# A change to a kernel

A Trainium2 kernel in raw Bass. Each change is traced through the code before it is run; then its result is given, and at the end why.

## The inputs

From the reference program:

~~~python
kernel_name = 'mk_pixart_seq_d4_seqx_r4_d05e4d'
~~~

The reference program's inputs, by name, type and shape:

~~~text
x: float32 [2, 1024, 256]
ctx_1024: float32 [2, 64, 256]
cond_1024: float32 [2, 256]
L0_xcond_Wq: float32 [256, 256]
L0_xcond_bq: float32 [256]
L0_xcond_Wkv: float32 [256, 512]
L0_xcond_bkv: float32 [512]
L0_xcond_Wp: float32 [256, 256]
L0_xcond_bp: float32 [256]
L0_xcond_Wss_q: float32 [256, 512]
L0_xcond_bss_q: float32 [512]
L0_xcond_Wss_kv: float32 [256, 512]
L0_xcond_bss_kv: float32 [512]
L1_xcond_ln_gamma: float32 [256]
L1_xcond_ln_beta: float32 [256]
L1_xcond_Wq: float32 [256, 256]
L1_xcond_Wk: float32 [256, 256]
L1_xcond_Wv: float32 [256, 256]
L1_xcond_router_W: float32 [768, 3]
L1_xcond_router_b: float32 [3]
L1_xcond_e_w1: float32 [3, 768, 512]
L1_xcond_e_b1: float32 [3, 512]
L1_xcond_e_w2: float32 [3, 512, 256]
L1_xcond_e_b2: float32 [3, 256]
L1_xcond_gate_w1: float32 [768, 256]
L1_xcond_gate_b1: float32 [256]
L1_xcond_gate_w2: float32 [256, 256]
L1_xcond_gate_b2: float32 [256]
L1_xcond_out_w: float32 [256, 256]
L1_xcond_out_b: float32 [256]
L2_xcond_W_mod: float32 [256, 1536]
L2_xcond_b_mod: float32 [1536]
L2_xcond_W_qkv: float32 [256, 768]
L2_xcond_b_qkv: float32 [768]
L2_xcond_W_proj: float32 [256, 256]
L2_xcond_b_proj: float32 [256]
L2_xcond_W_qc: float32 [256, 256]
L2_xcond_b_qc: float32 [256]
L2_xcond_W_kvc: float32 [256, 512]
L2_xcond_b_kvc: float32 [512]
L2_xcond_W_cproj: float32 [256, 256]
L2_xcond_b_cproj: float32 [256]
L2_xcond_W_mlp1: float32 [256, 1024]
L2_xcond_b_mlp1: float32 [1024]
L2_xcond_W_mlp2: float32 [1024, 256]
L2_xcond_b_mlp2: float32 [256]
L3_xcond_w_ada: float32 [256, 2304]
L3_xcond_b_ada: float32 [2304]
L3_xcond_w_qkv: float32 [256, 768]
L3_xcond_b_qkv: float32 [768]
L3_xcond_w_so: float32 [256, 256]
L3_xcond_b_so: float32 [256]
L3_xcond_w_q: float32 [256, 256]
L3_xcond_b_q: float32 [256]
L3_xcond_w_kv: float32 [256, 512]
L3_xcond_b_kv: float32 [512]
L3_xcond_w_co: float32 [256, 256]
L3_xcond_b_co: float32 [256]
L3_xcond_w_m1: float32 [256, 2048]
L3_xcond_b_m1: float32 [2048]
L3_xcond_w_m2: float32 [1024, 256]
L3_xcond_b_m2: float32 [256]
~~~

## The kernel

This version passes the check below. Parts that the changes do not touch are left out, as marked.

~~~python
from contextlib import ExitStack
import numpy as np
import concourse.bass as bass
import concourse.mybir as mybir
F32 = mybir.dt.float32
F32R = mybir.dt.float32r
ALU = mybir.AluOpType
ACT = mybir.ActivationFunctionType
X = mybir.AxisListType.X
P = 128
D = 256
KC = D // P
B = 2
L = 1024
T = L // P
NB = 2
TB = T // NB
BLK = TB * P
H = 16
HD = D // H
HC = P // HD
S = 64
# ... lines 23 to 27 left out
NC_HID = HID // P
TOPK = 16
VS = HD + 1
QK_SCALE = float(HD) ** -0.5
L1_SCALE = float(D) ** -0.5
EPS5, EPS6 = 1e-5, 1e-6
LOWEST = -3.4028234663852886e38
M_SC_Q, M_SH_Q, M_SC_KV, M_SH_KV = 0, 2, 4, 6
M_SH_A, M_SC_A, M_G_A, M_SH_M, M_SC_M, M_G_M = 8, 10, 12, 14, 16, 18
M3_SH_SA, M3_SC_SA, M3_G_SA, M3_SH_CA, M3_SC_CA, M3_G_CA, M3_SH_ML, M3_SC_ML, M3_G_ML = range(20, 38, 2)
# ... lines 38 to 45 left out
C_BQ3, C_BK3, C_BQ3C, C_BK3C, C_BM13 = 94, 96, 98, 100, 102
C_COND, C_B2 = 118, 122
N_COL = 128
N_LN, N_Q, N_RES = 8, 3, 8
N_HT = 2 * N_LN + 2
NP = H // 2
N_RING = 2 + H * T + NP
# ... lines 53 to 59 left out
N_UNIT = T * KC
N_CU = NB * KC
# ... lines 62 to 64 left out
N_ROW = 8
R_G_A, R_G_SA, R_G_CA, R_BP0, R_B_A, R_BCP, R_B_SA, R_B_CA = range(N_ROW)
# ... lines 67 to 73 left out
def build(nc, out, g):
    es = ExitStack()
    with es:
# ... lines 77 to 91 left out
        ident = keep("ident", [P, P])
# ... lines 93 to 118 left out
        hT = keep("hT", [P, NB, KC, BLK])
# ... lines 120 to 135 left out
        RA = region(40 * 1024 + 64)
        RC1 = region(34 * 1024)
        RC2 = region(24 * 1024)
        RF = region(48 * 1024)
# ... lines 140 to 152 left out
        (wproj, wqc, wcp, wm1, wm2, wqkv3, wso, wq3, wco), e1 = weights(RC1, [
            ("wproj", [P, KC, D]), ("wqc", [P, KC, D]), ("wcp", [P, KC, D]), ("wm1", [P, KC, HID]),
            ("wm2", [P, NC_HID, D]), ("wqkv3", [P, KC, 3 * D]), ("wso", [P, KC, D]), ("wq3", [P, KC, D]),
            ("wco", [P, KC, D])])
# ... lines 157 to 177 left out
        qT = at("qT", [P, NB, KC, BLK], F32, RF + 8 * K1)
        oT = at("oT", [P, NB, KC, BLK], F32, RF + 8 * K1)
        ring = at("ring", [P, 4, BLK], F32, RF + 16 * K1)
        kblk = at("kblk", [P, KC, HC, S], F32, RF + 16 * K1)
# ... lines 182 to 219 left out
        hs = at("hs", [P, NB, 2, KC, BLK], F32R, RF + 24 * K1)
# ... lines 221 to 230 left out
        taken = at("taken", [P, 2, H * S], F32, RA + 16 * K1)
        prob3 = at("prob3", [P, 3, H * S], F32, RA + 24 * K1)
        v3 = at("v3", [P, T, H, 32], F32, RA)
        kp3 = at("kp3", [P, NB, 2, KC, BLK], F32, RA + 16 * K1)
        ps = es.enter_context(nc.psum_tensor("ps", [P, 8, 512], F32))
# ... lines 236 to 243 left out
        ln_turned, hT_ready = sem("ln_turned"), sem("hT_ready")
        q_done, qT_ready = sem("q_done"), sem("qT_ready")
        kblk_ready, kpair_ready, cm_ready, cm_read, cm_turned, maxT_ready, cs_ready, cs_exp, csum_done, cpv_done, co_ready = (sem(n) for n in (
            "kblk_ready", "kpair_ready", "cm_ready", "cm_read", "cm_turned", "maxT_ready", "cs_ready", "cs_exp", "csum_done", "cpv_done", "co_ready"))
        ts_ready, ts_read, top_marked, top_sub, top_exp, top_ready, tp_turned, tpT_ready, tpv_done, to_ready, to_turned, toT_ready = (sem(n) for n in (
# ... lines 249 to 262 left out
        h2_done, h2_ready, w22_done = sem("h2_done"), sem("h2_ready"), sem("w22_done")
# ... lines 264 to 266 left out
        v_done, v_ready, v2_clear = sem("v_done"), sem("v_ready"), sem("v2_clear")
        ring_ready, ring_read, hi_ready, lo_ready, full_done, full_ready = (sem(n) for n in (
# ... lines 269 to 271 left out
        w_split, hs_lo, h2_lo = sem("w_split"), sem("hs_lo"), sem("h2_lo")
# ... lines 273 to 276 left out
        wt_ready, wt_read, wm_turned, maxW_ready, ws_ready, wp_exp, wpv_done, wo_ready = (sem(n) for n in (
# ... lines 278 to 382 left out
        def _(pe):
# ... lines 384 to 492 left out
            for b in range(B):
                v_ctx, kw = v_ctx2[:, b, :, :, :], kw2[:, b, :, :]
                def keep_busy(bank, times):
                    for _ in range(times):
                        pe.matmul(ps[:, bank, :], filler[:, 0:P], filler[:, :], start=True, stop=True)
                def ln(i, k, bank=None, b=b):
                    bank = 4 * k if bank is None else bank
                    for t in range(TB):
                        pe.wait_ge(xhat_ready, b * 2 * N_LN * TB + (2 * i + k) * TB + t + 1)
                        for c in range(KC):
                            ins = pe.transpose(ps[:, bank + c, t * P:(t + 1) * P], xhat[:, TB * k + t, c * P:(c + 1) * P], ident[:, :])
                    ins.then_inc(ln_turned, 1)
                def query(i, k, ln_i, w, bank=None, b=b):
                    bank = 4 * k + 2 if bank is None else bank
                    linear(bank, w, 0, hT[:, k], (hT_ready, b * 2 * N_HT + 2 * (ln_i + k))).then_inc(q_done, 1)
                    linear(bank + 1, w, 1, hT[:, k]).then_inc(q_done, 1)
                def residual(i, k, bank=None, whole=False):
                    bank = 4 * k if bank is None else bank
                    for c in range(KC):
                        if not whole or c == 0:
                            pe.wait_ge(yT_ready, b * 12 + 2 * (2 * YT_ORDER[i] + k) + (KC if whole else c + 1))
                        for t in range(TB):
                            turned = yT7[:, c, :] if (i, k) == (7, 1) else yT[:, k, c, :]
                            ins = pe.transpose(ps[:, bank + t // 2, t % 2 * D + c * P:t % 2 * D + (c + 1) * P],
                                               turned[:, t * P:(t + 1) * P], ident[:, :])
                            if c == KC - 1 and t % 2:
                                ins.then_inc(y_turned, 1)
                def projection(row, k, w, src, bank, sources):
                    column = row_of[:, N_ROW * b + row:N_ROW * b + row + 1].broadcast_to([64, P])
                    for j in range(TB // 2):
                        if j == 0 and sources[0] is not None:
                            pe.wait_ge(*sources[0])
                        pe.matmul(ps[:, bank + j, :], column, row_hl[:, :].unsqueeze(1).broadcast_to([64, 2, D]), start=True, stop=False)
                    for c in range(KC):
                        if sources[c + 1] is not None:
                            pe.wait_ge(*sources[c + 1])
                        for t in range(TB):
                            ins = pe.matmul(ps[:, bank + t // 2, t % 2 * D:(t % 2 + 1) * D], src[:, k, c, t * P:(t + 1) * P], w[:, c, :],
                                            start=False, stop=c == KC - 1 and t % 2 == 1)
                            if c == KC - 1 and t % 2:
                                ins.then_inc(y_turned, 1)
                def context_attention(i, norm, col, wq, step, w):
                    t0, h0, u0 = b * T + T // 2 * i, b * 2 * NB + NB * i, b * 2 * N_CU + N_CU * i
# ... lines 536 to 565 left out
                    def sums(u):
                        bank = (4, 6, 4, 0)[u]
                        pe.wait_ge(cs_exp, 2 * (u0 + u) + 2)
                        if u == 0:
                            pe.wait_ge(cm_read, t0 + T // 2)
                        if u == 2:
                            pe.wait_ge(co_ready, u0 + 1)
# ... lines 573 to 579 left out
                        ins.then_inc(cpv_done, 1)
                    led = i == 0 and b > 0
# ... lines 582 to 588 stand in the diff
                        if i == 0:
                            pe.wait_ge(set_act, 7)
                        ln(norm, 1)
                    pe.wait_ge(qT_ready, b * 2 * N_Q + 2 * i + 1)
                    pe.wait_ge(kpair_ready, b * 2 + i + 1)
                    if led:
                        linear(6, wq, 0, hT[:, 1], (hT_ready, b * 2 * N_HT + 2 * (col + 1))).then_inc(q_done, 1)
                        pe.wait_ge(x_final, b * NB)
                        token_scores(0)
                    else:
                        token_scores(0)
                        linear(6, wq, 0, hT[:, 1], (hT_ready, b * 2 * N_HT + 2 * (col + 1))).then_inc(q_done, 1)
                        token_scores(1)
                    linear(7, wq, 1, hT[:, 1]).then_inc(q_done, 1)
# ... lines 603 to 605 left out
                    pe.wait_ge(qT_ready, b * 2 * N_Q + 2 * i + 2)
# ... lines 607 to 619 left out
                    sums(3)
                    values(3)
# ... lines 622 to 627 stand in the diff
                n0, j0 = b * 2 * MC, b * 2 * E
                def evidence_scores(k):
                    pe.wait_ge(hT_ready, b * 2 * N_HT + 2 * (2 + k + 1))
                    if k == 1:
                        pe.wait_ge(hs1_hi, b * NB + NB)
                    for t in range(TB):
                        for c in range(KC):
                            ins = pe.matmul(ps[:, 3 + k, t * (S + E):(t + 1) * (S + E)], hT[:, k, c, t * P:(t + 1) * P], kw[:, c, :],
# ... lines 636 to 789 left out
                linear(0, wqk2, 0, hT[:, 0]).then_inc(full_done, 1)
                residual(1, 1)
                pe.wait_ge(v_ready, b * NB + 1)
                linear(2, wqk2, KC, hT[:, 0]).then_inc(full_done, 1)
# ... lines 794 to 804 left out
                def take_key():
                    n = keys[0]
                    keys[0] += 1
                    if n >= 3:
# ... lines 809 to 817 stand in the diff
                    r = slice(64 * e, 64 * e + 3 * HD)
                    bank = take()
                    for half in range(2):
                        ins = pe.matmul(ps[:, bank + half, :], qx[r, p % 4, t * P:(t + 1) * P], kx[r, p % 4, half * 512:(half + 1) * 512],
                                        start=True, stop=True)
                    ins.then_inc(ring_ready, 1)
                def turn_maxima(p):
                    bank = take_key()
                    pe.wait_ge(mt_ready, b * NP + p + 1)
                    pe.transpose(ps[0:4 * T, bank, 0:P], mhl[:, p % 2, :, :, :].rearrange("p e i t -> p (e i t)").bitcast(F32), ident[:, :]).then_inc(st_ready, 1)
# ... lines 828 to 846 left out
                def finish(p):
                    bank = take()
                    pe.wait_ge(acc_read, b * NP + p + 1)
                    for j in range(TB):
                        ins = pe.transpose(ps[:, bank, j * P:(j + 1) * P], accS[:, p % 2, j * P:(j + 1) * P], ident[:, :])
                    ins.then_inc(ring_ready, 1)
# ... lines 853 to 863 stand in the diff
                    if m == 2 * T:
                        pe.wait_ge(gates_ready, b + 1)
                    if n >= 0:
                        if n == 0:
                            pe.wait_ge(fill_ld, b * 64 + 64)
# ... lines 869 to 878 stand in the diff
                        query_scores(q, at_m)
                    if m < 4:
                        full_step(m + 4)
# ... lines 882 to 900 left out
                for k in range(NB):
                    pe.wait_ge(ring_read, b * N_RING + N_RING)
                    for c in range(KC):
                        for t in range(TB):
                            ins = pe.transpose(ps[:, 4 * k + c, t * P:(t + 1) * P], xhat[:, TB * k + t, c * P:(c + 1) * P], ident[:, :])
# ... lines 906 to 908 left out
                h0 = b * 2 * N_HT + 12
                projection(R_B_A, 0, wproj, hT, 2, (None, (hT_ready, h0 + 1), (hT_ready, h0 + 2)))
                projection(R_B_A, 1, wproj, hT, 6, (None, (hT_ready, h0 + 3), (hT_ready, h0 + 4)))
# ... lines 912 to 927 stand in the diff
                            ins = pe.matmul(ps[:, 4 + 2 * k + j, :], w2s[:, wp, m, j * P:(j + 1) * P], gelus[sp][:, m % 4, :],
# ... lines 929 to 938 stand in the diff
                        if m >= 2:
                            pe.wait_ge(h2_lo, n0 + n - 1)
# ... lines 941 to 943 left out
                        if k == 1 and m == 4:
                            residual(4, 0, bank=4, whole=True)
                        if k == 1 and m == 7:
                            ln(5, 0, bank=4)
                u0 = b * N_UNIT
                def window_linear(k, m):
                    linear(4 * k + m, wqkv3, m, hT[:, k], (hT_ready, b * 2 * N_HT + 2 * (12 + k)) if m == 0 else None).then_inc(qk3_done, 1)
# ... lines 951 to 958 left out
                def window_tokens(u, part):
# ... lines 960 to 962 left out
                    if part == 1:
                        pe.wait_ge(wt_half, u0 + u + 1)
# ... lines 965 to 981 left out
                def window_scores(u):
# ... lines 983 to 986 left out
                    else:
                        pe.wait_ge(wp_exp, u0 + u)
# ... lines 989 to 998 left out
                def window_values(u):
                    t, c = u // KC, u % KC
                    pe.wait_ge(wp_exp, u0 + u + 1)
                    if u == 0:
                        pe.wait_ge(v3_clear, b + 1)
                    if u >= 2:
                        pe.wait_ge(wo_ready, u0 + u - 1)
                    for part in range(2):
                        for odd in range(2):
                            for j in range(4):
                                h = 2 * j + odd
                                lhsT = v3[:, t, HC * c + h, :] if part == 0 else ones_win[:, odd, :]
# ... lines 1011 to 1016 stand in the diff
                window_linear(0, 2)
# ... lines 1018 to 1036 left out
                window_tokens(8, 1)
                for u in range(N_UNIT):
# ... lines 1039 to 1068 stand in the diff
                        pe.wait_ge(toT_ready, t0 + t)
                    for half in range(2):
# ... lines 1071 to 1077 stand in the diff
                    for j in range(HC):
                        ins = pe.matmul(ps[:, 3, 64 * j:64 * (j + 1)], probT[:, t % 2, j, :], vx[:, j, :], start=True, stop=True)
                    ins.then_inc(tpv_done, 1)
                def top_turn_outputs(t):
                    pe.wait_ge(to_ready, t0 + t + 1)
                    for c in range(KC):
                        ins = pe.transpose(ps[:, 2, c * P:(c + 1) * P], o_tok[:, t % 2, c * P:(c + 1) * P], ident[:, :])
# ... lines 1085 to 1109 left out
                def down(n):
# ... lines 1111 to 1116 left out
                    for j in range(KC):
                        cols = slice(j * P, (j + 1) * P)
                        for i, (w, part) in enumerate(((hi[:, cols], prod_hi), (w3b_lo[:, m, cols], prod_hi), (hi[:, cols], prod_lo))):
# ... lines 1120 to 1131 stand in the diff
                        keep_busy(5, 4)
# ... lines 1133 to 1141 stand in the diff
                top_scores(6)
                top_turn(4)
                top_values(4)
                top_scores(7)
                top_turn_outputs(4)
                keep_busy(5, 8)
                ln(7, 0, 6)
                keep_busy(5, 8)
# ... lines 1150 to 1200 left out
        def _(act):
# ... lines 1202 to 1245 left out
            for b in range(B):
                mod = mod2[:, b, :]
                def ln(i, k, cols, bank=None, b=b):
                    bank = 4 * k if bank is None else bank
                    act.wait_ge(ln_turned, b * 2 * N_LN + 2 * i + k + 1)
                    def evict(dst, c):
                        if cols is None:
                            return act.activation(dst, ps[:, bank + c, :], ACT.Copy)
                        table, scale, bias = cols
                        return affine(dst, ps[:, bank + c, :], table[:, scale + c:scale + c + 1], table[:, bias + c:bias + c + 1])
                    def high(c):
                        return hs1[:, k, c, :] if i == 1 else hs[:, k, 0, c, :] if i == 4 else hs3[k][:, c, :]
                    if i in (4, 7):
                        for c in range(KC):
                            evict(high(c), c).then_inc(hs2_hi if i == 4 else hs3_hi, 1)
                    for c in range(KC):
                        evict(hT[:, k, c, :], c).then_inc(hT_ready, 1)
                    if i == 1:
                        for c in range(KC):
                            ins = evict(high(c), c)
                        ins.then_inc(hs1_hi, 1)
                def query(i, k, col, bank=None, b=b):
                    bank = 4 * k + 2 if bank is None else bank
                    for c in range(KC):
                        act.wait_ge(q_done, b * 4 * N_Q + 2 * (2 * i + k) + c + 1)
                        ins = affine(qT[:, k, c, :], ps[:, bank + c, :], 1.0, colT[:, col + c:col + c + 1])
                    ins.then_inc(qT_ready, 1)
                def residual(k, bank, scale, bias, dst=yT):
                    for c in range(KC):
                        affine(dst[:, c, :] if dst is yT7 else dst[:, k, c, :], ps[:, bank + c, :], mod[:, scale + c:scale + c + 1],
                               bias[:, c:c + 1]).then_inc(yT_ready, 1)
                def context_attention(i, norm, norm_cols, col, next_ln, cols):
                    h0, u0 = b * 2 * NB + NB * i, b * 2 * N_CU + N_CU * i
# ... lines 1279 to 1281 left out
                    def exp(u):
                        act.wait_ge(cs_ready, u0 + u + 1)
                        if u >= 2:
                            act.wait_ge(cpv_done, u0 + u - 1)
                        for r in range(0, 4, 2):
                            act.activation(ctxT[:, u % 2, r:r + 2, :], ps[:, r:r + 2, :], ACT.Exp, scale=QK_SCALE).then_inc(cs_exp, 1)
# ... lines 1288 to 1325 left out
                for n in range(NB * MC):
# ... lines 1327 to 1348 left out
                    elif n == 20:
                        ln(2, 0, (mod, M_SC_A, M_SH_A), 2)
                u0 = b * N_RING
                keys, turned = [0], {}
                def high_part(qk, k):
# ... lines 1354 to 1360 stand in the diff
                    n = keys[0]
                    keys[0] += 1
                    act.wait_ge(st_ready, b * N_KEY + n + 1)
                    return 4 + n % 3
                def maximum_rows(p):
                    act.activation(mxT[:, p % 2, :], ps[0:4 * T, next_key(), 0:P], ACT.Copy).then_inc(st_read, 1)
                def probabilities(p, u):
                    for half in range(2):
# ... lines 1369 to 1372 left out
                        act.activation(pt[:, u % 8, half * 512:(half + 1) * 512], ps[:, bank, :], ACT.Exp, scale=QK_SCALE).then_inc(st_read, 1)
                def outputs(p):
                    act.wait_ge(pv2_done, b * T * NP + T * p + T)
                    if p >= 2:
                        act.wait_ge(ring_ready, u0 + turned[p - 2])
                    act.activation(accS[:, p % 2, :], ps[:, 7, :], ACT.Copy).then_inc(acc_read, 1)
# ... lines 1379 to 1386 stand in the diff
                act.activation(gates[:, 0:2, :], ps[:, 5, :].rearrange("p (j n) -> p j n", j=2), ACT.Copy)
                act.activation(gates[:, 2, :], ps[:, 6, 0:D], ACT.Copy).then_inc(gates_ready, 1)
# ... lines 1389 to 1391 left out
                for qk in range(2):
                    act.activation(dense[2 * qk][:, :], full[qk], ACT.Copy).then_inc(hi_ready, 1)
# ... lines 1394 to 1443 left out
                ln(5, 1, (mod, M3_SC_SA, M3_SH_SA))
                u0 = b * N_UNIT
                def window_maxima(k):
                    act.wait_ge(wm_turned, b * NB + k + 1)
                    act.activation(maxW[:, k, :], ps[:, 2 - 2 * k, :], ACT.Copy).then_inc(maxW_ready, 1)
                def window_exp(u):
                    act.wait_ge(ws_ready, u0 + u + 1)
# ... lines 1451 to 1474 stand in the diff
                        if t >= 2:
                            act.wait_ge(tpv_done, t0 + t - 1)
                        act.activation(probT[:, t % 2, 4 * half:4 * half + 4, :], ps[:, 2 + half, :].rearrange("p (j q) -> p j q", q=P), ACT.Copy).then_inc(tpT_ready, 1)
                def outputs3(t):
                    act.wait_ge(to_turned, t0 + t + 1)
                    act.activation(oT[:, t // TB, :, t % TB * P:(t % TB + 1) * P], ps[:, 2, 0:D].rearrange("p (c q) -> p c q", c=KC), ACT.Copy).then_inc(toT_ready, 1)
# ... lines 1481 to 1489 left out
                def product_hi(n):
# ... lines 1491 to 1494 left out
                        act.wait_ge(prod_dve, b * N_DVE3 + n + 1 - N_POOL3)
                    act.activation(prod_hi[k][:, m % 4, :], gate3[k][:, m % 4, :], ACT.Copy).then_inc(h3_hi, 1)
# ... lines 1497 to 1512 stand in the diff
                exp(4)
                top_copy(6)
                turned(4)
                top_copy(7)
                outputs3(4)
                exp(5)
                ln(7, 0, (mod, M3_SC_ML, M3_SH_ML), 6)
# ... lines 1520 to 1559 left out
        def _(dve):
            steps = [0]
            def link(ins):
                steps[0] += 1
                ins.then_inc(dve_step, 1)
                dve.wait_ge(dve_step, steps[0])
# ... lines 1566 to 1612 left out
            def statistics(b, i, k):
                o = TB * ((2 * b + k) % 3)
                for t in range(TB):
                    ins = dve.bn_stats(st[:, k, t, :], x[:, o + t, :])
                link(ins)
                for t in range(TB):
                    ins = dve.bn_aggr(mv[:, k, t, :], st[:, k, t, :])
                link(ins)
                dve.tensor_scalar(ve[:, k, :], mv[:, k, :, 1], EPS5 if i < 2 else EPS6, None, ALU.add).then_inc(ve_ready, 1)
            def normalise(b, i, k):
                o = TB * ((2 * b + k) % 3)
                dve.wait_ge(rstd_ready, b * 2 * N_LN + 2 * i + k + 1)
                for t in range(TB):
                    dve.tensor_scalar(xhat[:, TB * k + t, :], x[:, o + t, :], mv[:, k, t, 0:1], rstd[:, k, t:t + 1], ALU.subtract, ALU.mult).then_inc(xhat_ready, 1)
# ... lines 1627 to 1692 left out
            for b in range(B):
                v_ctx, kT, rc = v_ctx2[:, b, :, :, :], kT2[:, :, :, b, :], rc2[:, b, :]
                def residual(i, k, bank=None):
                    bank = 4 * k if bank is None else bank
                    for j in range(TB // 2):
                        dve.wait_ge(y_turned, b * 4 * N_RES + 2 * (2 * i + k) + j + 1)
                        o = TB * ((2 * b + k) % 3) + 2 * j
                        two = x[:, o:o + 2, :].rearrange("p t d -> p (t d)")
                        ins = dve.tensor_tensor(two, two, ps[:, bank + j, :], ALU.add)
                    return ins
# ... lines 1703 to 1709 left out
                def build_keys(i):
                    for c in range(KC):
                        dve.tensor_tensor(kblk[:, c, :, :], kT[:, i, c, :].unsqueeze(1).broadcast_to([P, HC, S]),
                                                head_mask[:, :].unsqueeze(2).broadcast_to([P, HC, S]), ALU.mult)
                    dve.tensor_copy(vx[:, :, 0:2 * HD], v_ctx[:, i, :, :])
                    dve.tensor_copy(vx[:, :, 2 * HD:], ones_ctx[:, :].unsqueeze(1).broadcast_to([P, HC, 64 - 2 * HD])).then_inc(kblk_ready, 1)
# ... lines 1716 to 1724 left out
                def context_attention(i, step):
                    t0, u0 = b * T + T // 2 * i, b * 2 * N_CU + N_CU * i
# ... lines 1727 to 1749 left out
                def evidence_centre(k):
                    dve.wait_ge(p1s_done, b * NB + k + 1)
                    sc = evidence(k)[:, :, 0:S]
# ... lines 1753 to 1874 left out
                u0 = b * N_RING
# ... lines 1876 to 1903 left out
                for qk in range(2):
                    place()
                    low_part(qk, 1).then_inc(ring_read, 1)
# ... lines 1907 to 1918 left out
                pair_keys(b, 1)
                residual_norm(2)
# ... lines 1921 to 1928 stand in the diff
                tokens_lo(0)
                for n in range(NB * NC_HID):
                    hidden_lo(n)
                    if n == 1:
                        link(residual(3, 1, 6))
                        statistics(b, 4, 1)
# ... lines 1935 to 1963 left out
                def window_divide(u):
                    t, c = u // KC, u % KC
                    dve.wait_ge(wpv_done, w0 + u + 1)
                    r = rs[:, u % 2 * P:(u % 2 + 1) * P]
                    link(dve.reciprocal(r, ps[:, 2 + u % 2, P:2 * P]))
                    dve.tensor_tensor(oT[:, t // TB, c, t % TB * P:(t % TB + 1) * P], ps[:, 2 + u % 2, 0:P], r, ALU.mult).then_inc(wo_ready, 1)
                normalise(b, 5, 1)
                add_v3(0)
                for u in range(TB * KC):
# ... lines 1973 to 1994 stand in the diff
                    dve.wait_ge(ts_read, t0 + t + 1)
                    dve.sem_inc(passed, 1)
# ... lines 1997 to 1999 left out
                def mark(t):
# ... lines 2001 to 2003 left out
                    dve.wait_ge(top_marked, t0 + t + 1)
# ... lines 2005 to 2009 left out
                def mark_next(t):
                    for h in range(H):
                        ins = dve.match_replace(taken_by_head(t)[:, h, :], m8[:, t % 2, h, 8:16], taken_by_head(t)[:, h, :], LOWEST)
# ... lines 2013 to 2019 stand in the diff
                def tokens3_lo(k):
                    dve.wait_ge(hT_ready, b * 2 * N_HT + 2 * (16 + k + 1))
                    dve.tensor_tensor(hTlo[:, k, :, :], hT[:, k, :, :], hs3[k][:, :, :].bitcast(F32), ALU.subtract).then_inc(hs3_lo[k], 1)
                def times(n):
                    k, m = n // NC_HID, n % NC_HID
                    dve.wait_ge(h3_read, n0 + n + 1)
                    dve.tensor_tensor(gate3[k][:, m % 4, :], gate3[k][:, m % 4, :], up3[k][:, m % 4, :], ALU.mult).then_inc(prod_dve, 1)
                def product_lo(n):
                    k, m = n // NC_HID, n % NC_HID
                    dve.wait_ge(h3_hi, n0 + n + 1)
                    dve.tensor_tensor(prod_lo[k][:, m % 4, :], gate3[k][:, m % 4, :], prod_hi[k][:, m % 4, :].bitcast(F32), ALU.subtract).then_inc(lo_dve, 1)
                def add(k, bank):
                    link(residual(6, k, bank))
                    statistics(b, 7, k)
                for t in range(T):
# ... lines 2035 to 2055 stand in the diff
                product_lo(5)
                times(6)
                normalise(b, 7, 1)
# ... lines 2059 to 2062 left out
                for n in range(NC_HID, 2 * NC_HID):
# ... lines 2064 to 2066 left out
                    if n == NC_HID + 2:
                        residual(7, 0, 2).then_inc(x_final, 1)
# ... lines 2069 to 2083 left out
        def _(pool):
# ... lines 2085 to 2093 left out
            for b in range(B):
                def ln(i, blocks=range(NB)):
                    for k in blocks:
                        pool.wait_ge(ve_ready, b * 2 * N_LN + 2 * i + k + 1)
                        pool.tensor_tensor(rstd[:, k, :], ve[:, k, :], minus_half[:, :], ALU.pow).then_inc(rstd_ready, 1)
# ... lines 2099 to 2178 left out
                for i, (parts, w) in enumerate(((w1s, wm1), (w2s, wm2))):
                    pool.tensor_copy(parts[:, 0, :, :], w[:, :, :]).then_inc(weight_hi, 1)
                    pool.wait_ge(weight_hi, b * 7 + 2 + i + 1)
                    pool.tensor_tensor(parts[:, 1, :, :], w[:, :, :], parts[:, 0, :, :].bitcast(F32), ALU.subtract).then_inc(w_split, 1)
                def split3(i, hi, lo, whole):
                    pool.tensor_copy(hi, whole).then_inc(weight_hi, 1)
                    pool.wait_ge(weight_hi, b * 7 + 4 + i + 1)
                    pool.tensor_tensor(lo, whole, hi.bitcast(F32), ALU.subtract).then_inc(w3_split, 1)
# ... lines 2187 to 2190 left out
                pool.wait_ge(q_done, b * 4 * N_Q + 8)
# ... lines 2192 to 2195 left out
                pool.wait_ge(h2_done, b * NB * NC_HID + NB * NC_HID)
# ... lines 2197 to 2203 left out
                split3(2, w3b_hi[1][:, :, :], w3b_lo[:, NC_HID // 2:, :], w3b[:, NC_HID // 2:, :])
                ln(6, (0,))
# ... lines 2206 to 2212 stand in the diff
                    pool.tensor_tensor(hTlo[:, k, :, :], hT[:, k, :, :], hs3[k][:, :, :].bitcast(F32), ALU.subtract).then_inc(hs3_lo[k], 1)
                n0 = b * NB * NC_HID
                def times(n):
                    pool.wait_ge(h3_read, n0 + n + 1)
                    pool.tensor_tensor(gate3[0][:, n % 4, :], gate3[0][:, n % 4, :], up3[0][:, n % 4, :], ALU.mult).then_inc(prod_pool, 1)
                def product_lo(n):
                    pool.wait_ge(h3_hi, n0 + n + 1)
                    pool.tensor_tensor(prod_lo[0][:, n % 4, :], gate3[0][:, n % 4, :], prod_hi[0][:, n % 4, :].bitcast(F32), ALU.subtract).then_inc(lo_pool, 1)
# ... lines 2221 to 2274 left out
~~~

## The check

Each version is built for the chip and then run in the instruction-level simulator with its race detector on. The run must end, and the outputs must be finite and agree with the reference within bounds. A version can fail by a data race, a semaphore race, a deadlock, NaN or inf, wrong values, a read of memory that it has not written, or a refusal by the build. The simulator fills memory that was never written with NaN and refuses most reads of bytes that still belong to an earlier tile.

## Change 1, to the kernel above

~~~diff
--- before.py
+++ after.py
@@ -582,7 +582,11 @@
                     if not led:
                         if i == 0:
                             pe.wait_ge(set_dve, 14)
+                        if i == 1:
+                            keep_busy(4, 5)
                         ln(norm, 0)
+                        if i == 1:
+                            keep_busy(4, 2)
                         if i == 0:
                             pe.wait_ge(wq_ld, 2 * 16)
                         query(i, 0, col, wq)
@@ -622,6 +626,7 @@
                     row = (R_BP0, R_BCP)[i]
                     projection(row, 0, w, oT, 2, (None, (co_ready, u0 + 2), None))
                     projection(row, 1, w, oT, 4 + 2 * i, ((co_ready, u0 + 3 - i), (co_ready, u0 + 3), (co_ready, u0 + 4)))
+                    keep_busy(6 * (1 - i), 5)
                     ln(step + 1, 0, bank=2 * i)
                 context_attention(0, 0, 0, wq0, 0, wp0)
                 pe.wait_ge(ra_ld, b * N_RA + N_RA)
@@ -809,9 +814,9 @@
                         pe.wait_ge(st_read, b * N_KEY + n - 2)
                     return 4 + n % 3
                 def full_step(j):
-                    qk, k, c = j // 4, j // 2 % 2, j % 2
+                    qk, k, c = j // 2 % 2, j // 4, j % 2
                     ins = pe.matmul(ps[:, 4 + 2 * qk + k, :], wqk2[:, c, (qk * KC + 1) * P:(qk * KC + 2) * P], hT[:, k, c, :], start=c == 0, stop=c == KC - 1)
-                    if j == 7:
+                    if j in (5, 7):
                         ins.then_inc(full_done, 1)
                 def query_scores(p, u):
                     e, t = 1 - u % 2, u // 2
@@ -853,11 +858,13 @@
                 linear(take() + 1, wqk2, 0, hT[:, 1], (hT_ready, b * 2 * N_HT + 10)).then_inc(ring_ready, 1)
                 linear(take() + 1, wqk2, KC, hT[:, 1]).then_inc(ring_ready, 1)
                 values(1)
-                for j in range(4):
-                    full_step(j)
+                full_step(0)
+                full_step(1)
+                pe.wait_ge(v_ready, b * NB + NB)
+                full_step(2)
+                full_step(3)
                 pe.wait_ge(v2_clear, b + 1)
-                pe.wait_ge(v_ready, b * NB + NB)
-                keep_busy(6, 7)
+                keep_busy(7, 7)
                 for n in range(-LEAD, UNITS):
                     (p, u), m = divmod(n, 2 * T), n + LEAD
                     q, at_m = divmod(m, 2 * T)
@@ -869,10 +876,10 @@
                         if u == 0:
                             pe.wait_ge(mrow_ld[p % 2], b * N_MROW * NP // 2 + N_MROW * (p // 2 + 1))
                         key_scores(p, u, 0)
-                    if m == 5:
+                    if m == 4:
                         pe.wait_ge(full_ready, b * 2 + 1)
-                    if m >= 5 and n < 4:
-                        keep_busy(4 if m < 2 * T else 7, 2 if n < 0 else 1)
+                    if m >= 4 and n < 4:
+                        keep_busy(4 if m < 2 * T else 7, 3 if n < 0 else 1)
                     if m < UNITS:
                         if at_m == 0:
                             pe.wait_ge(spread_ld[q % 4], b * 2 * N_SPR + N_SPR * (q // 4 + 1))
@@ -912,16 +919,17 @@
                 context_attention(1, 3, 8, wqc, 3, wcp)
                 TERMS = ((0, 0), (1, 0), (0, 1))
                 n0 = b * 2 * NC_HID
-                def hidden_features(k, m):
-                    for wp, sp in TERMS:
-                        if m == 0 and sp == 1:
-                            pe.wait_ge(hs_lo, b * NB + k + 1)
+                def hidden_features(k, m, terms=TERMS):
+                    for wp, sp in terms:
                         for c in range(KC):
+                            if m == 0 and sp == 1:
+                                pe.wait_ge(hs_lo, b * NB * KC + k * KC + c + 1)
                             if m == 0 and (wp, sp) == (0, 0):
                                 pe.wait_ge(hs2_hi, b * NB * KC + k * KC + c + 1)
                             ins = pe.matmul(ps[:, m % 4, :], w1s[:, wp, c, m * P:(m + 1) * P], hs[:, k, sp, c, :],
                                             start=(wp, sp, c) == (0, 0, 0), stop=(sp, c) == (1, KC - 1))
-                    ins.then_inc(h2_done, 1)
+                    if terms[-1] == TERMS[-1]:
+                        ins.then_inc(h2_done, 1)
                 def hidden_out(k, m):
                     for j in range(KC):
                         for wp, sp in TERMS:
@@ -929,10 +937,15 @@
                                             start=m == 0 and (wp, sp) == (0, 0), stop=m == NC_HID - 1 and sp == 1)
                     ins.then_inc(w22_done, 1)
                 pe.wait_ge(w_split, b * 2 + 2)
+                keep_busy(0, 3)
+                for m in range(2):
+                    hidden_features(0, m, TERMS[0:2])
+                for m in range(2):
+                    hidden_features(0, m, TERMS[2:])
                 for k in range(NB):
                     for m in range(NC_HID + 2):
                         n = k * NC_HID + m
-                        if m < NC_HID:
+                        if 2 <= n and m < NC_HID:
                             if n >= 4:
                                 pe.wait_ge(h2_ready, n0 + n - 3)
                             hidden_features(k, m)
@@ -1011,6 +1024,18 @@
                                 ins = pe.matmul(ps[32 * j:32 * j + 32, 2 + u % 2, part * P:(part + 1) * P], lhsT, wprobT[:, u % 2, h, :],
                                                 start=odd == 0, stop=odd == 1)
                     ins.then_inc(wpv_done, 1)
+                t0 = b * T
+                def top_scores(t):
+                    if t % TB == 0:
+                        pe.wait_ge(qT_ready, b * 2 * N_Q + 4 + t // TB + 1)
+                    if t == 0:
+                        pe.wait_ge(kblk_ready, b + 1)
+                    else:
+                        pe.wait_ge(ts_read, t0 + t)
+                    for c in range(KC):
+                        ins = pe.matmul(ps[:, c, :], qT[:, t // TB, c, t % TB * P:(t % TB + 1) * P],
+                                        kblk[:, c, :, :].rearrange("p h s -> p (h s)"), start=True, stop=True)
+                    ins.then_inc(ts_ready, 1)
                 window_linear(0, 0)
                 window_linear(0, 1)
                 residual(4, 1)
@@ -1039,30 +1064,21 @@
                     window_scores(u)
                     if u + 9 < N_UNIT:
                         window_tokens(u + 9, 0)
+                    if u == 9:
+                        projection(R_B_SA, 0, wso, oT, 0, (None, (wo_ready, u0 + N_UNIT // 2), None))
                     if u:
                         window_values(u - 1)
                     if u + 9 < N_UNIT:
                         window_tokens(u + 9, 1)
                     if u == 7:
                         window_turn_maxima(1)
-                    elif u == 9:
-                        projection(R_B_SA, 0, wso, oT, 0, (None, (wo_ready, u0 + N_UNIT // 2), None))
+                    elif u == 11:
+                        ln(6, 0, bank=0)
+                    elif u == 12:
+                        query(2, 0, 14, wq3, bank=0)
                     elif u == 13:
-                        ln(6, 0, bank=0)
-                query(2, 0, 14, wq3, bank=0)
+                        top_scores(0)
                 window_values(N_UNIT - 1)
-                t0 = b * T
-                def top_scores(t):
-                    if t % TB == 0:
-                        pe.wait_ge(qT_ready, b * 2 * N_Q + 4 + t // TB + 1)
-                    if t == 0:
-                        pe.wait_ge(kblk_ready, b + 1)
-                    else:
-                        pe.wait_ge(ts_read, t0 + t)
-                    for c in range(KC):
-                        ins = pe.matmul(ps[:, c, :], qT[:, t // TB, c, t % TB * P:(t % TB + 1) * P],
-                                        kblk[:, c, :, :].rearrange("p h s -> p (h s)"), start=True, stop=True)
-                    ins.then_inc(ts_ready, 1)
                 def top_turn(t):
                     pe.wait_ge(top_ready, t0 + t + 1)
                     if t:
@@ -1071,7 +1087,7 @@
                         if half and t:
                             pe.wait_ge(to_ready, t0 + t)
                         for j in range(4):
-                            ins = pe.transpose(ps[:, 2 + half, j * P:(j + 1) * P], prob3[:, t % 3, (4 * half + j) * P:(4 * half + j + 1) * P], ident[:, :])
+                            ins = pe.transpose(ps[:, 2 + half, j * P:(j + 1) * P], prob3[:, (t + 2) % 3, (4 * half + j) * P:(4 * half + j + 1) * P], ident[:, :])
                         ins.then_inc(tp_turned, 1)
                 def top_values(t):
                     pe.wait_ge(tpT_ready, t0 * 2 + 2 * t + 2)
@@ -1120,12 +1136,11 @@
                             ins = pe.matmul(ps[:, 6 * (1 - k) + j, :], w, part[k][:, m % 4, :],
                                             start=m == 0 and i == 0, stop=m == NC_HID - 1 and i == 2)
                     ins.then_inc(w32_done, 1)
-                top_scores(0)
+                top_scores(1)
+                keep_busy(6, 10)
                 projection(R_B_SA, 1, wso, oT, 4, (None, (wo_ready, u0 + N_UNIT), None))
-                top_scores(1)
-                keep_busy(3, 8)
-                ln(6, 1)
-                query(2, 1, 14, wq3)
+                top_scores(2)
+                keep_busy(6, 8)
                 for t in range(TB):
                     if t:
                         top_scores(t + 2)
@@ -1133,9 +1148,12 @@
                         top_turn_outputs(t - 1)
                         keep_busy(5, 10)
                     top_turn(t)
+                    top_values(t)
                     if t == 0:
-                        top_scores(2)
-                    top_values(t)
+                        keep_busy(6, 5)
+                        ln(6, 1)
+                        keep_busy(6, 4)
+                        query(2, 1, 14, wq3)
                 keep_busy(5, 4)
                 top_turn_outputs(3)
                 projection(R_B_CA, 0, wco, oT, 4, (None, (toT_ready, t0 + TB), None))
@@ -1354,7 +1372,7 @@
                     col = (C_BQ2, C_BK2)[qk]
                     affine(dense[2 * qk][:, k * BLK:(k + 1) * BLK], ps[:, 2 * qk + k, :], 1.0, colT[:, col:col + 1]).then_inc(hi_ready, 1)
                 for qk in range(2):
-                    act.wait_ge(full_done, b * 3 + qk + 1)
+                    act.wait_ge(full_done, b * 4 + qk + 1)
                     high_part(qk, 0)
                 ln(2, 1, (mod, M_SC_A, M_SH_A))
                 def next_key():
@@ -1379,8 +1397,8 @@
                 for qk in range(2):
                     act.wait_ge(ring_ready, u0 + qk + 1)
                     high_part(qk, 1)
-                act.wait_ge(full_done, b * 3 + 3)
                 for qk in range(2):
+                    act.wait_ge(full_done, b * 4 + 2 + qk + 1)
                     col = (C_BQ2, C_BK2)[qk] + 1
                     affine(full[qk], ps[:, 4 + 2 * qk:6 + 2 * qk, :].rearrange("p a q -> p (a q)"), 1.0, colT[:, col:col + 1]).then_inc(full_ready, 1)
                 act.wait_ge(gates_spread, b + 1)
@@ -1451,24 +1469,27 @@
                     if u >= 2:
                         act.wait_ge(wpv_done, u0 + u - 1)
                     act.activation(wprobT[:, u % 2, :, :].rearrange("p (r o) q -> p r (o q)", o=2), ps[:, 4:8, 0:2 * P], ACT.Exp, scale=QK_SCALE).then_inc(wp_exp, 1)
+                t0 = b * T
+                def top_copy(t):
+                    act.wait_ge(ts_ready, t0 + t + 1)
+                    if t >= 3:
+                        act.wait_ge(tp_turned, 2 * t0 + 2 * t - 4)
+                    act.activation(prob3[:, (t + 2) % 3, :], ps[:, 0:2, :].rearrange("p a n -> p (a n)"), ACT.Copy).then_inc(ts_read, 1)
                 window_queries_keys(1)
                 window_maxima(0)
                 for u in range(N_UNIT):
                     window_exp(u)
                     if u == 7:
                         window_maxima(1)
+                    elif u == 11:
+                        ln(6, 0, (mod, M3_SC_CA, M3_SH_CA), 0)
+                    elif u == 12:
+                        query(2, 0, C_BQ3C, 0)
                     elif u == 13:
-                        ln(6, 0, (mod, M3_SC_CA, M3_SH_CA), 0)
-                query(2, 0, C_BQ3C, 0)
-                t0 = b * T
-                def top_copy(t):
-                    act.wait_ge(ts_ready, t0 + t + 1)
-                    if t >= 3:
-                        act.wait_ge(tp_turned, 2 * t0 + 2 * t - 4)
-                    act.activation(prob3[:, t % 3, :], ps[:, 0:2, :].rearrange("p a n -> p (a n)"), ACT.Copy).then_inc(ts_read, 1)
+                        top_copy(0)
                 def exp(t):
                     act.wait_ge(top_sub, t0 + t + 1)
-                    act.activation(prob3[:, t % 3, :], prob3[:, t % 3, :], ACT.Exp, scale=QK_SCALE).then_inc(top_exp, 1)
+                    act.activation(prob3[:, (t + 2) % 3, :], prob3[:, (t + 2) % 3, :], ACT.Exp, scale=QK_SCALE).then_inc(top_exp, 1)
                 def turned(t):
                     for half in range(2):
                         act.wait_ge(tp_turned, 2 * t0 + 2 * t + half + 1)
@@ -1497,16 +1518,17 @@
                 def mlp3_out(k):
                     act.wait_ge(w32_done, n0 + k * NC_HID + NC_HID)
                     residual(k, 6 * (1 - k), M3_G_ML, mod[:, M_BG + 8:M_BG + 8 + KC], yT7 if k else yT)
-                top_copy(0)
                 top_copy(1)
                 exp(0)
+                top_copy(2)
+                turned(0)
                 ln(6, 1, (mod, M3_SC_CA, M3_SH_CA))
+                exp(1)
                 query(2, 1, C_BQ3C)
-                turned(0)
-                top_copy(2)
                 for t in range(1, TB):
                     outputs3(t - 1)
-                    exp(t)
+                    if t > 1:
+                        exp(t)
                     top_copy(t + 2)
                     turned(t)
                 outputs3(3)
@@ -1921,8 +1943,9 @@
                 context_attention(1, 3)
                 n0 = b * NB * NC_HID
                 def tokens_lo(k):
-                    dve.wait_ge(hT_ready, b * 2 * N_HT + 2 * (10 + k + 1))
-                    dve.tensor_tensor(hs[:, k, 1, :, :], hT[:, k, :, :], hs[:, k, 0, :, :].bitcast(F32), ALU.subtract).then_inc(hs_lo, 1)
+                    for c in range(KC):
+                        dve.wait_ge(hT_ready, b * 2 * N_HT + 2 * (10 + k) + c + 1)
+                        dve.tensor_tensor(hs[:, k, 1, c, :], hT[:, k, c, :], hs[:, k, 0, c, :].bitcast(F32), ALU.subtract).then_inc(hs_lo, 1)
                 def hidden_lo(n):
                     dve.wait_ge(h2_ready, n0 + n + 1)
                     dve.tensor_tensor(gelus[1][:, n % 4, :], gelu[:, n % 4, :], gelus[0][:, n % 4, :].bitcast(F32), ALU.subtract).then_inc(h2_lo, 1)
@@ -1973,22 +1996,21 @@
                     window_maximum(u)
                 add_v3(1)
                 window_maximum(TB * KC)
-                for u in range(N_UNIT):
+                for u in range(N_UNIT - 2):
                     if u + 9 < N_UNIT:
                         window_maximum(u + 9)
+                    if u == 9:
+                        link(residual(5, 0, 0))
+                        statistics(b, 6, 0)
                     if u:
                         window_divide(u - 1)
-                    if u == 10:
-                        link(residual(5, 0, 0))
-                        statistics(b, 6, 0)
-                    elif u == 11:
+                    if u == 8:
+                        build_keys(2)
+                    elif u == 10:
                         normalise(b, 6, 0)
-                    elif u == 13:
-                        build_keys(2)
-                window_divide(N_UNIT - 1)
                 t0 = b * T
                 def scores_by_head(t):
-                    return prob3[:, t % 3, :].rearrange("p (h s) -> p h s", s=S)
+                    return prob3[:, (t + 2) % 3, :].rearrange("p (h s) -> p h s", s=S)
                 def taken_by_head(t):
                     return taken[:, t % 2, :].rearrange("p (h s) -> p h s", s=S)
                 def best(t):
@@ -2013,7 +2035,7 @@
                     link(ins)
                 def mask(t):
                     dve.wait_ge(top_exp, t0 + t + 1)
-                    dve.scalar_tensor_tensor(prob3[:, t % 3, :], taken[:, t % 2, :], LOWEST, prob3[:, t % 3, :], ALU.is_equal, ALU.mult).then_inc(top_ready, 1)
+                    dve.scalar_tensor_tensor(prob3[:, (t + 2) % 3, :], taken[:, t % 2, :], LOWEST, prob3[:, (t + 2) % 3, :], ALU.is_equal, ALU.mult).then_inc(top_ready, 1)
                 def divide(t):
                     outputs(t, 3, t0, tpv_done, to_turned, to_ready)
                 n0 = b * NB * NC_HID
@@ -2035,21 +2057,26 @@
                     best(t)
                     if t == TB + 1:
                         add(0, 4)
+                    elif t == 0:
+                        window_divide(N_UNIT - 3)
+                    elif t == 1:
+                        normalise(b, 6, 1)
                     mark(t)
                     if t == 0:
-                        link(residual(5, 1))
-                        statistics(b, 6, 1)
+                        window_divide(N_UNIT - 2)
+                        window_divide(N_UNIT - 1)
                     if t in (TB, TB + 1):
                         divide(t - 1)
                     if t == TB + 1:
                         normalise(b, 7, 0)
                     next_best(t)
-                    if t == 0:
-                        normalise(b, 6, 1)
                     if t and t not in (TB, TB + 1):
                         divide(t - 1)
                     mark_next(t)
                     mask(t)
+                    if t == 0:
+                        link(residual(5, 1))
+                        statistics(b, 6, 1)
                 divide(7)
                 times(5)
                 add(1, 0)
@@ -2206,7 +2233,7 @@
                 t0 = b * T
                 def centre(t):
                     pool.wait_ge(top_marked, t0 + t + 1)
-                    sc = prob3[:, t % 3, :].rearrange("p (h s) -> p h s", s=S)
+                    sc = prob3[:, (t + 2) % 3, :].rearrange("p (h s) -> p h s", s=S)
                     pool.tensor_tensor(sc, sc, m8[:, t % 2, :, 0].unsqueeze(2).broadcast_to([P, H, S]), ALU.subtract).then_inc(top_sub, 1)
                 def tokens3_lo(k):
                     pool.wait_ge(hT_ready, b * 2 * N_HT + 2 * (16 + k + 1))
~~~

### Trace

1. Hunks in order.
   - Context attention: `keep_busy(4, …)` around `ln(norm, 0)` for i=1, and `keep_busy(6*(1-i), 5)` after the projections.
   - `full_step`: qk and k swap roles, a second `full_done` increment is added, the `v_ready` wait moves, the filler goes to bank 7, and the `full_ready` wait moves to m=4.
   - MLP2: features are split by term, and `hs_lo` is counted per c.
   - Window loop, PE: projection (u=9), `ln(6,0)` (11), query (12) and `top_scores(0)` (13) move earlier.
   - `prob3` slot becomes `(t+2)%3` on PE, ACT, DVE and Pool.
   - The order of `ln(6,1)`, `query(2,1)` and `top_scores(1/2)` changes.
   - ACT: matching moves.
   - DVE: `tokens_lo` per c, `build_keys(2)` to u=8, loop cut to `N_UNIT - 2`, divides 13 to 15 and `residual(5,1)` placed in the t loop.

2. Does `keep_busy(4,5)` overwrite unread data? Banks 4 and 5 held the k=1 transposes before `projection(R_B_A, 1, …)`. That projection waits `(hT_ready, h0 + 3)` and `h0 + 4`, so ACT has read both. `ln(norm, 1)` writes banks 4 and 5 afterwards on PE itself, and the Trainium skill states that matmuls start and complete in program order.

3. Filler after the projections. For i=0 it hits bank 6, used by `values(1)` and read before `co_ready` u0+2, which projection 0 waits for. The projections use banks 2,3 and 4,5. For i=1 it hits bank 0, used by `values(3)` and covered by `(co_ready, u0 + 4)`; the projections use 2,3 and 6,7. The unread banks are left alone.

4. `full_step`: j=0,1 go to bank 4; 2,3 to bank 6; 4,5 to bank 5; 6,7 to bank 7.
   - j=5 completes banks 4,5 and j=7 completes 6,7.
   - Per batch `full_done` gets 2+2=4. ACT waits b*4+1, +2, +3, +4. The third covers `full[0]` (banks 4:6), the fourth `full[1]` (6:8).
   - The j=2 write to bank 6 follows the `v_ready` b*NB+NB wait, as does the filler on bank 7.
   - j=6 restarts bank 7 with `start=c == 0`.

5. Could m=4 with `full_ready` b*2+1 hang? j=5 is issued at m=1 and j=7 at m=3. ACT needs only `ring_ready` u0+1 and u0+2 first, and those linears precede the loop. Bank 4 is then read before its filler. The first key use of banks 5 and 6 is in lines left out and its order is unchanged.

6. MLP2 start. m=0 and m=1 use banks 0 and 1, each started at (0,0,0). The third term arrives later with start false, and nothing restarts either bank in between, so the accumulation survives. `h2_done` rises only with the last term: once for m=0, once for m=1. The loop skips n=0,1 through `2 <= n`, and n=2,3 need no `h2_ready`.
   - Does n=2 overwrite bank 2 before ACT evicts `ln(4,0)`? Term three of m=0 waited `hs_lo` for c=0 and c=1, each after `hT_ready` 21 and 22. Banks 2 and 3 are read by then.

7. `hs_lo` totals: 2 per k, 4 per batch; waits b*4+k*2+c+1 match. DVE waits `2 * (10 + k) + c + 1`, which follows the ACT write of hs part 0 on the same FIFO engine. Any other `hs_lo` waiter would be in lines left out.

8. Window loop, projection at u=9, banks 0,1. Bank 0 held the maxima of k=1, read by ACT after `window_exp(7)`. PE `window_scores(9)` waits `wp_exp` u0+9, so that read precedes. `wo_ready` u0+8 comes from `window_divide(7)` at DVE u=8, before DVE's `residual(5, 0, 0)` at u=9. No cycle.

9. `ln(6,0)`: DVE normalises at u=10 after `window_divide(9)`; PE turns at the end of u=11; ACT evicts after `window_exp(11)`, whose needs are `ws_ready` 12 and `wpv_done` 10, both earlier on PE. The query at u=12 and `top_scores(0)` at u=13 fit the same pattern. `qT_ready` threshold for t=0 is 4+0+1=5.

10. qT and oT share RF+8K. `query(2,0)` at u=12 writes qT[:,0], the bytes of oT[:,0]. Units 0 to 7 fill oT[:,0] and the projection at u=9 read it; `q_done` comes later on PE, so ACT is ordered behind. Divides 8 to 15 write oT[:,1] only. `query(2,1)` overwrites that after `projection(R_B_SA, 1, …)`. The alias is respected.

11. `build_keys(2)` at u=8 writes kblk at RF+16K, 4 KiB. It follows `window_divide(7)`, so units 0 to 7 are finished. Who else lives in those bytes is in lines left out.

12. prob3 against kp3. One slot is 1024*4 = 4 KiB. kp3 spans RA+16K to 32K, with k=1 at 24K to 32K. prob3 slots sit at 24K, 28K and 32K. t=0 now takes slot 2 (32K to 36K), outside kp3, while windows 14 and 15 still read kp3[:,1]. t=1 (slot 0) is copied after `window_exp(15)`, which waited `ws_ready` u0+16. taken slot 0 is at 16K to 20K, over kp3[:,0], which units 8 to 15 should not read if the keys go by block like `v3[:, t, …]`; DVE marks after divide 12. Other tenants of RA+32K are unseen.

13. Every printed user of prob3 changes alike. t=3 reuses slot 2 and waits `tp_turned` 2, both halves of t=0; t=4 reuses slot 0 with `tp_turned` 4.

14. Does the shortened DVE loop deadlock? Last trip u=13 does divide 12. PE `window_values(15)` waits `wo_ready` u0+14, so divide 13, which follows `best(0)`. That needs `ts_read` t0+1: ACT u=13, PE `top_scores(0)` at u=13, before values 13. Divides 14 and 15 follow `mark(0)` and need `wpv_done` 15 and 16. The chain advances.

15. After the loop, PE runs `top_scores(1)`, a bank 6 filler (read, since `window_values(15)` waited `wp_exp` 16), the projection and `top_scores(2)`. ACT runs copy 1, exp 0, copy 2, turned 0. `top_scores(2)` needs copy 1; `top_turn(0)` needs `mask(0)`, which needs exp 0. `mask(0)` follows divides 14 and 15, so banks 2 and 3 are free.

16. `residual(5,1)` now follows `mask(0)`, which needs Pool's `centre(0)`. If Pool did `ln(6,(1,))` before `centre(0)`, everything would stop. Pool's body is left out; `mark(0)` also preceded these statistics before, so centre first fits. This remains unproven.

17. `ln(6,1)`: DVE `normalise(b, 6, 1)` precedes `mark(1)`, and ACT's `ln(6,1)` precedes `exp(1)`; PE turns after `top_values(0)`. `exp(1)` needs `centre(1)`, after `mark(1)`. The loop skips t=1 with `if t > 1`, so exp runs once per t. `query(2,1)` uses banks 6,7, and its wait on `hT_ready` frees bank 5 for the later filler.

18. No printed line fails. The riskiest new access is `top_copy(0)` inside the window loop, closed by the slot shift `(t + 2) % 3` that keeps it off kp3. The leftover risk is Pool's unseen order and unseen tenants. A pass is forecast.

Verdict before the run: it passes the check (chance of passing: 82 in 100).

### Result

The version passed the check. It also gave the right result on a Trainium2 chip.

## Why change 1 passed

A near version failed with a data race:

~~~text
PsumBankConflict: PSUM bank conflict (core 0): DVE READ(ps) and the earlier PE WRITE(ps) both use PSUM bank 6, partitions 0-31, and nothing orders them: the earlier instruction is PE instruction #813 and engine DVE is only synchronized with PE instructions through #809.
Prior Instruction I-1321 :  PE Matmult out=[dt.float32@ps_set+3072:[[4096, 128], [1, 512]]] in=[dt.float32@hT_75_set+512:[[2048, 128], [1, 512]], dt.float32@wqk2_100_set+896:[[1024, 128], [1, 128]]] start_tensor_calc=False stop_tensor_calc=True tile_size=(128, 128) tile_position=(0, 0) 
[cut]
~~~

From that version to this one:

~~~diff
--- before.py
+++ after.py
@@ -859,8 +859,10 @@
                 linear(take() + 1, wqk2, KC, hT[:, 1]).then_inc(ring_ready, 1)
                 values(1)
-                for j in range(4):
-                    full_step(j)
+                full_step(0)
+                full_step(1)
+                pe.wait_ge(v_ready, b * NB + NB)
+                full_step(2)
+                full_step(3)
                 pe.wait_ge(v2_clear, b + 1)
-                pe.wait_ge(v_ready, b * NB + NB)
                 keep_busy(7, 7)
                 for n in range(-LEAD, UNITS):
~~~

The place most easily broken is the new bank order in `full_step`. With `qk, k, c = j // 2 % 2, j // 4, j % 2`, j=2 and j=3 write bank 6. The old formula gave banks 4 and 5 for j=0 to 3, and reached bank 6 only at j=4, after the `v_ready` wait. The new order moves bank 6 ahead of the wait's old position.

This version puts `pe.wait_ge(v_ready, b * NB + NB)` between `full_step(1)` and `full_step(2)`. The near version ran all four steps first. Its message names the write: `ps_set+3072` is 6 × 512, bank 6. `hT_75_set+512` is k=0, c=1, and `wqk2_100_set+896` is 512 + 3 × 128, so qk=1: this is j=3. DVE was synchronized only through #809, and the write is #813. The reader is likely the DVE eviction of `values(1)`, in lines left out.

The message decides that the pair was unordered; the Trainium skill's PSUM page gives the rule that two engines on one bank and quadrant must be kept apart by semaphore.

The filler's move to `keep_busy(7, 7)` belongs with this: bank 6 now holds a finished product until ACT reads `ps[:, 6:8]`, while bank 7 is restarted at j=6.

The trace in hindsight. The forecast was right. Step 4 decided it: it recounted the banks and noted that the j=2 write to bank 6 follows the `v_ready` wait. It did not say whose read that wait protects, and step 18 ranked `top_copy(0)` as riskiest instead. One sentence of step 11 is false: not all that shares RF+16K is in lines left out, since the printed `ring` is placed at the same `RF + 16 * K1`. 

Step 16 left Pool's order of `ln(6, (1,))` and `centre(0)` unproven. The pass settles that this order does not deadlock. Steps 11 and 12 left other tenants of RF+16K and RA+32K open; the runs showed no conflict there. Steps 2 and 12 also leaned partly on left-out lines, for ACT's read of banks 4 and 5 and for how `window_scores` indexes kp3.

To carry over. When a loop's index formula is permuted so that PSUM banks are written in another order, recompute the bank of every trip and check that the wait freeing each bank still stands before the first trip that writes it, fillers included.
